# A change to a kernel

A Trainium2 kernel in raw Bass. Each change is traced through the code before it is run; then its result is given, and at the end why.

## The inputs

From the reference program:

~~~python
kernel_name = 'mk_gps_d1_gnn_r8_ea4e23'
~~~

The reference program's inputs, by name, type and shape:

~~~text
x: float32 [12500, 256]
src: int32 [212500]
dst: int32 [212500]
edge_weight: float32 [212500]
L0_gnn_weight: float32 [256, 256]
L0_mix_Wqkv: float32 [768, 256]
L0_mix_ln1_g: float32 [256]
L0_mix_ln1_b: float32 [256]
L0_mix_W1: float32 [256, 256]
L0_mix_b1: float32 [256]
L0_mix_W2: float32 [256, 256]
L0_mix_b2: float32 [256]
L0_mix_ln2_g: float32 [256]
L0_mix_ln2_b: float32 [256]
L0_ffn_attention_mask: float32 [8, 1, 1, 512]
L0_ffn_wr: float32 [256, 1]
L0_ffn_br: float32 [1]
L0_ffn_w1: float32 [256, 1024]
L0_ffn_b1: float32 [1024]
L0_ffn_w2: float32 [1024, 256]
L0_ffn_b2: float32 [256]
~~~

## The kernel

This version passes the check below. Parts that the changes do not touch are left out, as marked.

~~~python
import concourse.bass as bass
from concourse import mybir
from contextlib import ExitStack
import numpy as np
N, C, E, HEADS, HID, NQKV = 12500, 256, 212500, 8, 1024, 768
P = 128
CC = C // P
# ... lines 8 to 13 stand in the diff
KB = 4
EQ = -(-E // (BE * KB))
NB = EQ * KB
ET = NB * BT
EJ = ET // P
EPAD = ET * P
GS = 256
RW = C + 2
RG = 8
NGMAX = (EPAD + NT * (GS - 1)) // GS
NGROUPS = 1 + NGMAX + RG + 1
GJ = -(-NGROUPS // P)
G = 7
NG = NT // G
def gps_layer_kernel(nc, x, src, dst, edge_weight, gnn_w, wqkv, ln1_g, ln1_b, w1, b1, w2, b2,
                     ln2_g, ln2_b, wr, br, fw1, fb1, fw2, fb2, out):
    F32, BF16, F16, I32, U32 = (mybir.dt.float32, mybir.dt.bfloat16, mybir.dt.float16, mybir.dt.int32,
                                mybir.dt.uint32)
    ALU, ACT, AX = mybir.AluOpType, mybir.ActivationFunctionType, mybir.AxisListType
    ds = bass.ds
# ... lines 34 to 43 left out
    rows_d = nc.dram_tensor("sorted_rows", [NGROUPS * GS, RW], F32).ap()
    gb_d = nc.dram_tensor("group_bucket", [GJ * P], I32).ap()
    with ExitStack() as ctx:
        def sb(name, shape, dt=F32):
            return ctx.enter_context(nc.sbuf_tensor(name, shape, dt))
        def sem(name):
            return ctx.enter_context(nc.semaphore(name))
        acc = sb("acc", [P, NT * C])
# ... lines 52 to 56 left out
        fw2_s = tabs[:, CC * HID:2 * CC * HID].rearrange("p (k c) -> p k c", c=C)
# ... lines 58 to 63 left out
        vec = sb("vec", [P, 7, C])
        LN1G, LN1B, LN2G, LN2B, B2, FB2, WR = range(7)
        b1_c = sb("b1_c", [P, CC])
        fb1_c = sb("fb1_c", [P, HID // P])
        br_c = sb("br_c", [P, 1])
        ident = sb("ident", [P, P])
# ... lines 70 to 74 left out
        before = sb("before", [P, P], BF16)
        ones_b = sb("ones_b", [P, P], BF16)
        zeros_b = sb("zeros_b", [P, 512], BF16)
        onesf = sb("onesf", [P, P])
        lane = sb("lane", [P, 1])
        cols = sb("cols", [P, P])
# ... lines 81 to 84 left out
        rowbuf = sb("rowbuf", [P, KB * BT, RW])
        oht = sb("oht", [P, 2, BE])
        win = sb("win", [P, KB, C])
        ohb = sb("ohb", [P, KB, BT * NT], BF16)
        posf = sb("posf", [P, KB * BT])
        posu = sb("posu", [P, KB * BT], U32)
        dsg = sb("dsg", [P, BT], U32)
        scr = sb("scr", [P, BT * NT])
        node = sb("node", [P, 14 * C])
# ... lines 94 to 98 left out
        wts = sb("wts", [P, NT])
        wcol = sb("wcol", [P, G])
        mv = sb("mv", [P, NT, 2])
        rstd = sb("rstd", [P, NT])
        tk = sb("tk", [P, 8])
        tki = tk[:, :].bitcast(I32)
# ... lines 105 to 110 stand in the diff
        cntb = sb("cntb", [P, 3], BF16)
        def part(at, *shape, of=acc):
            n = int(np.prod(shape))
            ap = of[:, at:at + n]
            if len(shape) == 1:
                return ap
            if len(shape) == 2:
                return ap.rearrange("p (a b) -> p a b", a=shape[0])
            return ap.rearrange("p (a b c) -> p a b c", a=shape[0], b=shape[1])
        GC = G * C
        x_g = [part(s * GC, G, C) for s in range(2)]
        xnT_g = [part((2 + s) * GC, G, C) for s in range(2)]
        sup_g = [part((4 + s) * GC, G, C) for s in range(2)]
        raw0 = 6 * GC
        rsrc, rdst, rew, fbkt, floc, fdst = (part(raw0 + k * ET, ET) for k in range(6))
        rrel = part(raw0 + 6 * ET, KB * BE)
        wraw = part(0, 10, C)
        offs = part(raw0, 16, BT * NT)
        bcmp = part(raw0 + 7000, GJ, NT)
        beforef = part(raw0 + 8000, P)
        xnT_b = [part(k * C, C) for k in range(2)]
        eq, rq, qTb, ek, rk, kk = (part((2 + 2 * k) * C, 2, C) for k in range(6))
# ... lines 133 to 139 stand in the diff
        zrow = node[:, 0:2 * RW]
        padi = node[0:1, 600:600 + EPAD - E].bitcast(I32)
        pf_row = node[0:1, 1200:1200 + NT + RG - 1].bitcast(I32)
        last_dst = node[0:1, 1420:1421].bitcast(I32)
        padj = node[0:1, 1500:1500 + EPAD - E].bitcast(I32)
        gb_pj = node[:, 1400:1400 + GJ].bitcast(I32)
        ps = ctx.enter_context(nc.psum_tensor("ps", [P, 8, 512], F32))
        RANK, RELB, MSG, KVA, QPS, KVPS = 0, 1, 2, 4, 5, 6
        TPS, XTPS, HPS, YPS = 4, 6, 7, 6
        GRP = 4
        (padsrc, padded, w_in, raw_in, wraw_in, d0_in, iotas, consts, dstep, pstep) = (sem(n) for n in (
            "padsrc", "padded", "w_in", "raw_in", "wraw_in", "d0_in", "iotas", "consts", "dstep", "pstep"))
        (raw_ready, tab_mm, tab_read, viol_ready, viol_mm, flag_ready) = (sem(n) for n in (
            "raw_ready", "tab_mm", "tab_read", "viol_ready", "viol_mm", "flag_ready"))
        (hist_oh, hist_mm, base_ready, base_mm, meta_ready, gb_ready, gb_out, gb_in, cleared) = (sem(n) for n in (
            "hist_oh", "hist_mm", "base_ready", "base_mm", "meta_ready", "gb_ready", "gb_out", "gb_in", "cleared"))
        xg_in = [sem(f"xg_in{s}") for s in range(2)]
        xg_out = [sem(f"xg_out{s}") for s in range(2)]
        (xn_ready, tr_mm, xnT_ready, sup_mm, sup_ready) = (sem(n) for n in (
            "xn_ready", "tr_mm", "xnT_ready", "sup_mm", "sup_ready"))
        (oh_ready, rank_mm, rank_read, relb_mm, oht_ready, main_mm, row_ready, pos_ready, ws_ready) = (
            sem(n) for n in ("oh_ready", "rank_mm", "rank_read", "relb_mm", "oht_ready", "main_mm",
                             "row_ready", "pos_ready", "ws_ready"))
        win_in = [sem(f"win_in{k}") for k in range(KB)]
        scat = [sem(f"scattered{k}") for k in range(KB)]
        dsg_ready, gath = sem("dsg_ready"), sem("gathered")
        xnTb_in = [sem(f"xnTb_in{u}") for u in range(2)]
        (q_mm, kv_mm, elu_a, elu_v, kv_acc, q_out, kvb_ready) = (sem(n) for n in (
            "q_mm", "kv_mm", "elu_parts", "elu_done", "kv_acc", "q_out", "kvb_ready"))
        (qxn_in, x_in, t_mm, x1_ready, x1T_mm, x1T_ready, h_mm, h_ready, y_mm, mix_done) = (sem(n) for n in (
            "qxn_in", "x_in", "t_mm", "x1_ready", "x1T_mm", "x1T_ready", "h_mm", "h_ready", "y_mm", "mix_done"))
        abs_done = sem("abs_done")
        fw_in, last_in, t_read, xnb_read = (sem(n) for n in ("fw_in", "last_in", "t_read", "xnb_read"))
        passed = sem("passed")
        r_in = [sem(f"rows_in{k}") for k in range(KB)]
        (ohw_ready, grp_mm, acc_done, cnt_ready, cnt_mm, final_cnt, final_mm) = (sem(n) for n in (
            "ohw_ready", "grp_mm", "acc_done", "cnt_ready", "cnt_mm", "final_cnt", "final_mm"))
# ... lines 177 to 189 stand in the diff
        lanes = lambda d: d.rearrange("t p c -> p t c")
        xr = tiles_of(x[0:(NT - 1) * P, :])
# ... lines 192 to 198 stand in the diff
                at = (0, 6, 8)[k]
                sp.dma_start(wraw[:, at:at + n, :], a.rearrange("(k p) c -> p k c", p=P)).then_inc(wraw_in, 16)
            sp.dma_start(src_d[0:E], src).then_inc(padded, 16)
            sp.dma_start(dst_d[0:E], dst).then_inc(padded, 16)
            sp.dma_start(ew_d[0:E], edge_weight).then_inc(padded, 16)
            sp.wait_ge(padsrc, 2)
# ... lines 205 to 219 left out
            for k, v in enumerate((ln1_g, ln1_b, ln2_g, ln2_b, b2, fb2, wr.rearrange("a b -> (a b)"))):
                sp.dma_start(vec[:, k, :], v.partition_broadcast(P)).then_inc(w_in, 16)
# ... lines 222 to 225 left out
            sp.dma_start(br_c[:, :], br.partition_broadcast(P)).then_inc(w_in, 16)
            sp.wait_ge(tab_read, 6)
            def x_load(s, g):
                sp.dma_start(x_g[s][:, 0:G - 1, :], lanes(xr[ds(g * G, G - 1)])).then_inc(xg_in[s], 16)
                sp.dma_start(x_g[s][:, G - 1, :], x[ds((g * G + G - 1) * P, P), :]).then_inc(xg_in[s], 16)
            def x_load_last(s):
                sp.dma_start(x_g[s][:, 0:G - 1, :], lanes(xr[(NG - 1) * G:NT - 1])).then_inc(xg_in[s], 16)
                sp.dma_start(x_g[s][0:LASTROWS, G - 1, :], x[(NT - 1) * P:N, :]).then_inc(xg_in[s], 16)
            def stage_out(s, g):
                sp.wait_ge(xn_ready, G * (g + 1))
                sp.dma_start(lanes(tiles_of(xn_d)[ds(g * G, G)]), x_g[s]).then_inc(xg_out[s], 16)
                sp.wait_ge(xnT_ready, XNT0 + G * (g + 1))
                sp.dma_start(lanes(xnT_d[ds(g * G, G)]), xnT_g[s]).then_inc(xg_out[s], 16)
                sp.wait_ge(sup_ready, SUP0 + G * (g + 1))
                sp.dma_start(lanes(tiles_of(sup_d[0:NT * P])[ds(g * G, G)]), sup_g[s]).then_inc(xg_out[s], 16)
# ... lines 241 to 247 left out
            for s in range(2):
                stage_out(s, NG - 4 + s)
                sp.wait_ge(xg_out[s], 48 * (NG // 2 - 1))
# ... lines 251 to 261 left out
            for s in range(2):
                sp.wait_ge(xg_out[s], 48 * (NG // 2))
            sp.wait_ge(d0_in, 16)
            def window(i, k):
                b = KB * i + k
                sp.wait_ge(main_mm, 2 * b + 2)
                first = sp.value_load(d0_row[0:1, ds(b, 1)], min_val=0, max_val=N - 1)
                sp.dma_start(win[:, k, :], sup_d[ds(first, P), :]).then_inc(win_in[k], 16)
            def att_load(u, n):
                sp.dma_start(xnT_b[u], xnT_d[ds(n, 1)].rearrange("a p c -> (a p) c")).then_inc(xnTb_in[u], 16)
            def att_step(i, more):
                for k in range(KB):
                    if k == 3:
                        sp.wait_ge(elu_v, ELUV0 + 6 * i + 5)
                        sp.dma_start(lanes(qT_d[ds(2 * i, 2)]), qTb).then_inc(q_out, 16)
# ... lines 277 to 281 left out
                sp.sem_inc(q_free, 1)
# ... lines 283 to 291 left out
            def front_load(i):
                sp.dma_start(qTm, lanes(qT_d[ds(2 * i, 2)])).then_inc(qxn_in, 16)
                sp.dma_start(xnb, lanes(tiles_of(xn_d)[ds(2 * i, 2)])).then_inc(qxn_in, 16)
            def x_back(i, last=False):
                sp.dma_start(xb[:, 0, :], x[ds(2 * P * i, P), :]).then_inc(x_in, 16)
                if last:
                    sp.dma_start(xb[0:LASTROWS, 1, :], x[(NT - 1) * P:N, :]).then_inc(x_in, 16)
                else:
                    sp.dma_start(xb[:, 1, :], x[ds(2 * P * i + P, P), :]).then_inc(x_in, 16)
# ... lines 301 to 313 left out
            with sp.Fori(0, NT // 2 - 1) as i:
                mix_step(i)
            mix_step(NT // 2 - 1, front=False, last=True)
            with sp.Fori(2 * (NT // 2) + 1, EQ) as i:
# ... lines 318 to 322 left out
            sp.dma_start(fw1_s, fw1.rearrange("(k p) c -> p k c", p=P)).then_inc(fw_in, 16)
            sp.dma_start(fw2_s, fw2.rearrange("(k p) c -> p k c", p=P)).then_inc(fw_in, 16)
            steps = sp.value_load(meta[0:1, 1:2], min_val=1, max_val=NGMAX // RG + 1)
            with sp.Fori(0, steps) as i:
                for k in range(KB):
                    sp.wait_ge(grp_mm, RG * i + 2 * k + 2)
# ... lines 329 to 347 stand in the diff
            g.memset(zrow, 0.0).then_inc(padsrc, 1)
            g.memset(padi, NT * P - 1).then_inc(padsrc, 1)
            pool.wait_ge(last_in, 16)
            g.tensor_copy(padj, last_dst.to_broadcast([1, EPAD - E])).then_inc(padsrc, 1)
            g.iota(lane[:, :], [[0, 1]], base=0, channel_multiplier=1,
                   allow_small_or_imprecise_dtypes=True).then_inc(iotas, 1)
            g.iota(cols[:, :], [[1, P]], base=0, channel_multiplier=0,
                   allow_small_or_imprecise_dtypes=True).then_inc(iotas, 1)
            g.memset(zeros_b[:, :], 0.0).then_inc(iotas, 1)
            g.memset(ones_b[:, :], 1.0).then_inc(iotas, 1)
            g.memset(onesf[:, :], 1.0).then_inc(iotas, 1)
            g.memset(maskc[:, :], 1.0).then_inc(iotas, 1)
            g.memset(kvb[:, :, :], 0.0).then_inc(iotas, 1)
            g.iota(bits[:, :, :], [[2, 16], [0, 6]], base=0, channel_multiplier=0).then_inc(iotas, 1)
            pool.wait_ge(meta_ready, 1)
            with pool.Fori(0, NT + RG - 1) as i:
# ... lines 364 to 369 left out
            def scatter(i, k, first=False):
# ... lines 371 to 374 left out
                pool.sem_inc(passed, 1)
                with pool.If(wide > 0):
                    g.tensor_copy(dsg[:, :], dst_t[:, ds(BT * b, BT)]).then_inc(dsg_ready, 1)
                    pool.wait_ge(dsg_ready, b + 1)
                    pool.sem_inc(passed, 1)
                    for t in range(BT):
                        g.indirect_dma_start(rowbuf[:, BT * k + t, 0:C], None, sup_d,
                                             bass.IndirectOffsetOnAxis(dsg[:, t:t + 1], 0)).then_inc(gath, 16)
                    pool.wait_ge(gath, 16 * BT * (b + 1))
                    pool.sem_inc(passed, 1)
                for t in range(BT):
                    s = BT * k + t
                    g.indirect_dma_start(rows_d, bass.IndirectOffsetOnAxis(posu[:, s:s + 1], 0),
                                         rowbuf[:, s, :], None).then_inc(scat[k], 16)
                if not first:
                    pool.wait_ge(scat[(k - 1) % KB], 16 * BT * (i + (k > 0)))
                    pool.sem_inc(rows_left, 1)
            pool.sem_inc(rows_left, LEFT0)
            for k in range(KB):
                scatter(0, k, first=k == 0)
            with pool.Fori(1, EQ) as i:
                for k in range(KB):
                    scatter(i, k)
            pool.sem_inc(acc_done, ACC0)
# ... lines 399 to 401 left out
            with pool.Fori(0, steps) as i:
                for k in range(KB):
                    for h in range(2):
                        group = RG * i + 2 * k + h
                        at = pool.value_load(gb_row[0:1, ds(group + 1, 1)], min_val=0, max_val=(NT - 1) * C)
                        pool.wait_ge(sums_ready, SUM0 + KB * i + k + 1)
# ... lines 408 to 413 stand in the diff
            pe.sem_inc(main_mm, MAIN0)
            pe.sem_inc(rank_mm, RANK0)
            pe.sem_inc(kv_acc, KVACC0)
            pe.sem_inc(grp_mm, GRP0)
            pe.wait_ge(consts, 5)
            pe.wait_ge(iotas, 8)
            def blocks(job, items):
                if job >= 8:
                    pe.wait_ge(tab_read, job - 7)
                for k, a in enumerate(items):
                    last = tp(ps[:, job % 8, k * P:(k + 1) * P], a, ident[:, :])
                last.then_inc(tab_mm, 1)
            pe.wait_ge(wraw_in, 48)
            for job, (rows, c) in enumerate((([0, 1, 2, 3], 0), ([4, 5], 0), ([0, 1, 2, 3], 1), ([4, 5], 1))):
# ... lines 428 to 438 left out
            mm(ps[0:1, 3, 0:1], tk[0:EQ, 0:1], onesf[0:EQ, 0:1], start=True, stop=True).then_inc(viol_mm, 1)
            hist = ps[0:EQ, RANK, 0:BT * NT]
            mm(hist, zeros_b[:, 0:EQ], zeros_b[:, 0:BT * NT], start=True, stop=False)
            with pe.Fori(0, EQ) as i:
                for k in range(KB):
                    pe.wait_ge(hist_oh, KB * i + k + 1)
                    pe.sem_inc(passed, 1)
                    mm(hist, onecol[:, ds(EQ - 1 - i, EQ)], ohb[:, k, :], start=False, stop=False).then_inc(hist_mm, 1)
            mm(hist, zeros_b[:, 0:EQ], zeros_b[:, 0:BT * NT], start=False, stop=True).then_inc(hist_mm, 1)
            pe.wait_ge(base_ready, 1)
            mm(ps[:, 1, 0:BT * NT], onesf[0:EQ, :], offs[0:EQ, 1, :], start=True, stop=True)
            mm(ps[0:EQ, 2, 0:BT * NT], beforef[0:EQ, 0:EQ], offs[0:EQ, 1, :], start=True, stop=True).then_inc(base_mm, 1)
# ... lines 451 to 453 left out
            with pe.Fori(0, NG // 2) as i:
                for n in range(2 * G):
# ... lines 456 to 459 left out
                    for c in range(CC):
                        last = tp(ps[:, 4 + n % 2, c * P:(c + 1) * P], x_g[s][:, t, c * P:(c + 1) * P], ident[:, :])
                    last.then_inc(tr_mm, 1)
                    pe.wait_ge(xnT_ready, XNT0 + tile + 1)
                    pe.wait_ge(sup_ready, tile + 1)
                    for c in range(CC):
                        last = mm(ps[:, 6 + n % 2, 0:C], xnT_g[s][:, t, c * P:(c + 1) * P], gw_s[:, c, :],
                                  start=c == 0, stop=c == CC - 1)
                    last.then_inc(sup_mm, 1)
# ... lines 469 to 474 left out
            def ranks(i, k, more=True):
# ... lines 476 to 486 left out
                mm(rank, before[:, :], ohb[:, k, :], start=False, stop=True).then_inc(rank_mm, 1)
            def messages(i, k):
                b = KB * i + k
                pe.wait_ge(win_in[k], 16 * (i + 1))
                for h in range(2):
                    pe.wait_ge(row_ready, 2 * b + h + 1)
                    for t in range(2):
                        last = mm(ps[:, MSG + h, t * C:(t + 1) * C], oht[:, k % 2, (2 * h + t) * P:(2 * h + t + 1) * P],
                                  win[:, k, :], start=True, stop=True)
                    last.then_inc(main_mm, 1)
# ... lines 497 to 499 left out
            def qkv(i, u):
# ... lines 501 to 503 left out
                for m in range(CC):
                    for c in range(CC):
                        last = mm(ps[:, QPS, u * C + m * P:u * C + (m + 1) * P], wqkvT[:, c, m * P:(m + 1) * P],
                                  xnT_b[u][:, c * P:(c + 1) * P], start=c == 0, stop=c == CC - 1)
                last.then_inc(q_mm, 1)
                for c in range(CC):
                    last = mm(ps[:, KVPS + u, :], xnT_b[u][:, c * P:(c + 1) * P], wqkvT[:, c, C:3 * C],
                              start=c == 0, stop=c == CC - 1)
                last.then_inc(kv_mm, 1)
            def kv_sum(i, u):
# ... lines 514 to 516 left out
                for c in range(CC):
                    last = mm(ps[:, KVA, c * (P + 1):(c + 1) * (P + 1)], kk[:, u, c * P:(c + 1) * P],
                              vext[:, u, c, :], start=False, stop=False)
                last.then_inc(kv_acc, 1)
# ... lines 521 to 535 left out
            def attend(i):
                pe.wait_ge(qxn_in, 32 * (i + 1))
                pe.wait_ge(t_read, 2 * i + 2)
                for u in range(2):
                    for c in range(CC):
                        last = mm(ps[:, TPS + u, c * (P + 4):(c + 1) * (P + 4)], qTm[:, u, c * P:(c + 1) * P],
                                  kvb[:, c, :], start=True, stop=True)
                last.then_inc(t_mm, 1)
            def x1_transpose(i):
                pe.wait_ge(x1_ready, 2 * (i + 1))
                for c in range(CC):
                    for u in range(2):
                        last = tp(ps[:, XTPS, (2 * c + u) * P:(2 * c + u + 1) * P], x1[:, u, c * P:(c + 1) * P],
                                  ident[:, :])
                last.then_inc(x1T_mm, 1)
            def mlp_up(i):
                pe.wait_ge(x1T_ready, i + 1)
                for m in range(CC):
                    for c in range(CC):
                        last = mm(ps[:, HPS, m * C:(m + 1) * C], w1T[:, c, m * P:(m + 1) * P], x1T[:, c, :],
                                  start=c == 0, stop=c == CC - 1)
                last.then_inc(h_mm, 1)
            def mlp_down(i):
                pe.wait_ge(h_ready, 2 * (i + 1))
                for u in range(2):
# ... lines 561 to 563 left out
                    last = mm(ps[:, YPS, u * C:(u + 1) * C], onesf[0:1, :], vec[0:1, B2, :], start=False, stop=True)
                last.then_inc(y_mm, 1)
# ... lines 566 to 593 left out
            with pe.Fori(0, steps) as i:
                for k in range(KB):
                    pe.wait_ge(r_in[k], 16 * (i + 1))
                    pe.wait_ge(sums_ready, KB * i + k + 1)
                    for h in range(2):
                        grp = RG * i + 2 * k + h
                        for t in range(2):
                            pe.wait_ge(ohw_ready, 2 * grp + t + 1)
                            s = 2 * h + t
                            last = mm(ps[:, GRP + k, h * C:(h + 1) * C], oht[:, k % 2, s * P:(s + 1) * P],
                                      rowbuf[:, BT * k + s, 0:C], start=t == 0, stop=t == 1)
                        last.then_inc(grp_mm, 1)
            with pe.Fori(0, 16) as i:
                pe.wait_ge(cnt_ready, i + 1)
                mm(ps[:, 0, 0:3], ones_b[:, :], cntb[:, :], start=True, stop=True).then_inc(cnt_mm, 1)
            pe.wait_ge(final_cnt, 1)
# ... lines 610 to 624 stand in the diff
                    pe.wait_ge(fh_ready, 8 * i + m + 1)
                    for c in range(CC):
                        last = mm(ps[:, 2 + m % 2, 0:C], fw1_s[:, c, m * P:(m + 1) * P],
                                  x3T[:, s, c * 2 * P:(c + 1) * 2 * P], start=c == 0, stop=c == CC - 1)
# ... lines 629 to 648 stand in the diff
            act.sem_inc(xnT_ready, XNT0)
            act.sem_inc(sup_ready, SUP0)
            act.sem_inc(row_ready, ROW0)
            act.sem_inc(elu_a, ELUA0)
            act.sem_inc(x3T_ready, XT0)
            act.sem_inc(fh_ready, FH0)
            act.sem_inc(sums_ready, SUM0)
# ... lines 656 to 660 left out
            for job, o in enumerate(outs):
# ... lines 662 to 671 left out
            def rows(i, k):
                b = KB * i + k
                act.wait_ge(rows_left, b + 1)
# ... lines 675 to 679 left out
                A(rowbuf[:, BT * k:BT * (k + 1), C:RW], ws_t[:, ds(BT * b, BT), :], ACT.Copy).then_inc(ws_ready, 1)
            def elu_parts(i, u):
# ... lines 682 to 690 left out
                A(vext[:, u, :, 0:P], ps[:, KVPS + u, C:2 * C].rearrange("p (c f) -> p c f", c=CC), ACT.Copy,
                  scale=maskc[:, ds(n, 1)]).then_inc(elu_a, 1)
            act.wait_ge(consts, 5)
            for s in range(2):
                act.wait_ge(xg_out[s], 48 * (NG // 2))
# ... lines 696 to 703 left out
            def make_oht(i, k):
# ... lines 705 to 709 left out
                A(oht[:, k % 2, :], oht[:, k % 2, :], ACT.Relu, bias=one[:, :], scale=-1.0).then_inc(oht_ready, 1)
# ... lines 711 to 724 left out
            A(spare[:, :], one[:, :], ACT.Gelu).then_inc(passed, 1)
# ... lines 726 to 731 left out
            def ffn(i, s):
                act.wait_ge(x3T_mm, i + 1)
                A(x3T[:, s, :], ps[:, 0, :], ACT.Copy).then_inc(x3T_ready, 1)
                for m in range(HID // P):
                    act.wait_ge(fh_mm, 8 * i + m + 1)
                    A(fhT[:, s, m, :], ps[:, 2 + m % 2, 0:C], ACT.Gelu_apprx_tanh,
                      bias=fb1_c[:, m:m + 1]).then_inc(fh_ready, 1)
            act.wait_ge(mix_done, MIX0 + NT // 2)
            steps = act.value_load(meta[0:1, 1:2], min_val=1, max_val=NGMAX // RG + 1)
            with act.Fori(0, steps) as i:
                for k in range(KB):
                    act.wait_ge(grp_mm, GRP0 + RG * i + 2 * k + 2)
                    act.wait_ge(acc_done, RG * i + 2 * k + 2)
                    A(sums[:, k, :], ps[:, GRP + k, :], ACT.Copy).then_inc(sums_ready, 1)
# ... lines 746 to 757 stand in the diff
            chain = Chain(dve, dstep)
            v_link = chain.link
            def newton(var, y, t):
                v_link(v.tensor_scalar(t.bitcast(I32), var.bitcast(I32), 1, None, ALU.logical_shift_right))
                v_link(v.tensor_scalar(y.bitcast(I32), t.bitcast(I32), -1.0, 1597463007.0, ALU.mult, ALU.add))
                for _ in range(3):
                    v_link(v.scalar_tensor_tensor(t, y, -0.5, y, ALU.mult, ALU.mult))
                    v_link(v.tensor_tensor(t, t, var, ALU.mult))
                    v_link(v.scalar_tensor_tensor(y, t, 1.5, y, ALU.add, ALU.mult))
            dve.wait_ge(iotas, 8)
            v.tensor_scalar(ident[:, :], cols[:, :], lane[:, 0:1], None, ALU.is_equal).then_inc(consts, 1)
            v.tensor_scalar(ident_h[:, :], cols[:, :], lane[:, 0:1], None, ALU.is_equal).then_inc(consts, 1)
            v.tensor_scalar(ident_hi[:, :], cols[:, :], lane[:, 0:1], float(LOW), ALU.is_equal,
                            ALU.mult).then_inc(consts, 1)
            v.tensor_scalar(before[:, :], cols[:, :], lane[:, 0:1], None, ALU.is_gt).then_inc(consts, 1)
            v.tensor_scalar(maskc[:, NT - 1:NT], lane[:, 0:1], float(LASTROWS), None, ALU.is_lt).then_inc(consts, 1)
# ... lines 774 to 781 left out
            v.sem_inc(oht_ready, OHT0)
            v.sem_inc(elu_v, ELUV0)
            v.sem_inc(rank_read, RREAD0)
            v.sem_inc(mix_done, MIX0)
            v.sem_inc(t_read, TREAD0)
# ... lines 787 to 800 left out
            chain.wait()
# ... lines 802 to 822 left out
            v.sem_inc(base_ready, 1)
# ... lines 824 to 832 left out
            a, b_, d = cs, cs2, 1
            while d < NT:
                v_link(v.tensor_copy(b_[:, 0:d], a[:, 0:d]))
                v_link(v.tensor_tensor(b_[:, d:NT], a[:, d:NT], a[:, 0:NT - d], ALU.add))
                a, b_, d = b_, a, 2 * d
# ... lines 838 to 842 left out
            first, fpart = offs[0:EQ, 9, :].bitcast(I32), offs[0:EQ, 10, :].bitcast(I32)
# ... lines 844 to 854 left out
            v.sem_inc(meta_ready, 1)
# ... lines 856 to 891 left out
            def edges(i, k, more=True, oht_made=False):
# ... lines 893 to 898 left out
                for t in range(BT):
                    q = slice(t * NT, (t + 1) * NT)
                    v.tensor_tensor_reduce(out=scr[:, q], in0=ps[:, RANK, q], in1=ohb[:, k, q], scale=1.0, scalar=0.0,
                                           op0=ALU.mult, op1=ALU.add,
                                           accum_out=posf[:, BT * k + t:BT * k + t + 1]).then_inc(rank_read, 1)
# ... lines 904 to 940 left out
            v.sem_inc(kvb_ready, 1)
            dve.wait_ge(w_in, 16 * 12)
            dve.wait_ge(q_out, 16 * (NT // 2))
            def norm_stats(a, src2):
                for u in range(2):
                    chain.inc(v.bn_stats(stats[:, a + u, :], src2[:, u, :]))
                chain.wait()
                dve.sem_inc(passed, 1)
                for u in range(2):
                    chain.inc(v.bn_aggr(mvs[:, a + u, :], stats[:, a + u, :]))
                chain.wait()
# ... lines 952 to 954 left out
            def norm_apply(a, src2, out2, g_, b_, done):
# ... lines 956 to 958 left out
                chain.wait()
# ... lines 960 to 963 left out
            def attention(i):
# ... lines 965 to 969 left out
                chain.wait()
                v_link(v.reciprocal(rz[:, :], rz[:, :]))
                for u in range(2):
                    v.tensor_tensor(
                        tmp[:, u, :].rearrange("p (c h d) -> p c h d", c=CC, d=32),
                        den[:, u, :, 0:P].rearrange("p c (h d) -> p c h d", d=32),
                        rz[:, 8 * u:8 * u + 8].rearrange("p (c h) -> p c h", c=CC).unsqueeze(3).to_broadcast(
                            [P, CC, 4, 32]), ALU.mult).then_inc(t_read, 1)
                dve.wait_ge(t_read, TREAD0 + 2 * (i + 1))
                v.tensor_tensor(tmp, tmp, xnb, ALU.add).then_inc(xnb_read, 1)
# ... lines 980 to 988 left out
            def second_norm(i):
                norm_apply(BACK, y2, y2, LN2G, LN2B, chain.inc)
                chain.wait()
                dve.wait_ge(x_in, 32 * (i + 1))
                v.tensor_tensor(acc[:, ds(2 * C * i, 2 * C)].rearrange("p (u c) -> p u c", u=2), y2, xb,
                                ALU.add).then_inc(mix_done, 1)
# ... lines 995 to 1022 left out
            with dve.Fori(0, steps) as i:
                for k in range(KB):
                    dve.wait_ge(r_in[k], 16 * (i + 1))
                    dve.wait_ge(grp_mm, RG * i + 2 * k + 6)
                    for s in range(BT):
                        r = BT * k + s
                        v.tensor_scalar(oht[:, k % 2, s * P:(s + 1) * P], cols[:, :], rowbuf[:, r, C + 1:C + 2],
                                        rowbuf[:, r, C:C + 1], ALU.is_equal, ALU.mult).then_inc(ohw_ready, 1)
            dve.wait_ge(acc_done, ACC0 + RG * steps)
            dve.sem_inc(passed, 1)
            with dve.Fori(0, NG) as i:
                chain.enter(i, 2 * G + 1)
                for t in range(G):
                    chain.inc(v.bn_stats(stats[:, t, :], acc[:, ds(i * GC + t * C, C)]))
                chain.wait()
                dve.sem_inc(passed, 1)
                for t in range(G):
                    chain.inc(v.bn_aggr(mvs[:, t, :], stats[:, t, :]))
                chain.wait()
                v_link(v.tensor_copy(mv[:, ds(G * i, G), :], mvs[:, :, :]))
            chain.leave(NG)
            v_link(v.tensor_scalar(newt[:, 1, :], mv[:, :, 1], EPS_LN, None, ALU.add))
            newton(newt[:, 1, :], rstd[:, :], newt[:, 0, :])
# ... lines 1046 to 1071 stand in the diff
                v_link(v.tensor_tensor(thr, c, sign, ALU.bitwise_xor))
            with dve.Fori(0, 16) as i:
                chain.enter(i, 12)
                pair = bits[:, ds(15 - i, 1), 0:3].rearrange("p a k -> p (a k)")
                turn = bits[:, ds(15 - i, 1), 3:6].rearrange("p a k -> p (a k)")
                v_link(v.tensor_tensor(candi[:, 0, :], key.to_broadcast([P, 3]), pair, ALU.bitwise_or))
                decode(candi[:, 0, :], candi[:, 1, :], candi[:, 2, :])
                for k in range(3):
                    chain.inc(v.tensor_scalar(hits[:, k, :], wm, cands[:, 2, k:k + 1], None, ALU.is_ge))
                chain.wait()
                with nc.allow_low_precision("counts below 128"):
                    v.tensor_reduce(cntb[:, :], hits, AX.X, ALU.add).then_inc(cnt_ready, 1)
                dve.wait_ge(cnt_mm, i + 1)
                v_link(v.tensor_scalar(candi[:, 3, :], ps[:, 0, 0:3], float(KEEP), -1.0, ALU.is_ge, ALU.mult))
                v_link(v.tensor_tensor(candi[:, 3, :], candi[:, 3, :], turn, ALU.bitwise_and))
                for k in range(3):
                    v_link(v.tensor_tensor(key, key, candi[:, 3, k:k + 1], ALU.bitwise_xor))
            chain.leave(16)
            decode(key, taken, tki[:, 3:4])
            gt, eqm = ohb[:, 0, 0:NT], ohb[:, 1, 0:NT]
            v_link(v.tensor_scalar(gt, wm, tk[:, 3:4], None, ALU.is_gt))
            v.tensor_scalar(eqm, wm, tk[:, 3:4], None, ALU.is_equal).then_inc(final_cnt, 1)
# ... lines 1094 to 1140 stand in the diff
    def inc(self, ins):
        ins.then_inc(self.sem, 1)
        self.n += 1
    def enter(self, i, per):
        self.before, self.n, self.i, self.per = self.n, 0, i, per
    def leave(self, count):
        assert self.n == self.per, (self.n, self.per)
        self.n, self.i = self.before + count * self.per, None
    def wait(self):
        at = self.n if self.i is None else self.before + self.i * self.per + self.n
        self.eng.wait_ge(self.sem, at)
    def link(self, ins):
        self.inc(ins)
        self.wait()
# ... lines 1155 to 1172 left out
~~~

## The check

Each version is built for the chip and then run in the instruction-level simulator with its race detector on. The run must end, and the outputs must be finite and agree with the reference within bounds. A version can fail by a data race, a semaphore race, a deadlock, NaN or inf, wrong values, a read of memory that it has not written, or a refusal by the build. The simulator fills memory that was never written with NaN and refuses most reads of bytes that still belong to an earlier tile.

## Change 1, to the kernel above

~~~diff
--- before.py
+++ after.py
@@ -8,6 +8,7 @@
 NT = (N + P - 1) // P
 LASTROWS = N - (NT - 1) * P
 KEEP = max(1, int(0.5 * N)) - 1
+FP = -(-KEEP // (2 * P))
 EPS_LN, EPS_ATTN = 1e-5, 1e-6
 BT = 4
 BE = BT * P
@@ -105,6 +106,9 @@
         minus_lane = sb("minus_lane", [P, 1])
         one = sb("one", [P, 1])
         spare = sb("spare", [P, 1])
+        idx = sb("idx", [P, NT])
+        place = sb("place", [P, NT])
+        idu = sb("idu", [P, 2, 2], U32)
         bits = sb("bits", [P, 16, 6], I32)
         cands = sb("cands", [P, 4, 3])
         candi = cands[:, :, :].bitcast(I32)
@@ -133,7 +137,10 @@
         vext = part(14 * C, 2, CC, P + 1)
         qTm, xnb, xb, tmp, x1, x1T, hT = (part(2 * C * k, 2, C, of=node) for k in range(7))
         sums = part(0, KB, 2 * C, of=node)
-        x3, x3T, fo = (part(4 * C * k, 2, 2 * C, of=node) for k in range(3))
+        x3 = [part(s * GC, GC, of=node) for s in range(2)]
+        prod = rowbuf[:, :, :].rearrange("p a b -> p (a b)")[:, 0:GC]
+        x3T, fo, base, fy = (part(4 * C * k, 2, 2 * C) for k in range(4))
+        xc = [part(16 * C + s * 2 * RW, 2, RW) for s in range(2)]
         y2 = wqkvT[:, 0, 0:2 * C].rearrange("p (u c) -> p u c", u=2)
         fhT = rowbuf[:, :, :].rearrange("p a b -> p (a b)")[:, 0:2 * 8 * 2 * P].rearrange(
             "p (s m r) -> p s m r", s=2, m=HID // P)
@@ -177,13 +184,19 @@
         (x3_ready, x3T_mm, x3T_ready, fh_mm, fh_ready, fy_mm, o_ready) = (sem(n) for n in (
             "x3_ready", "x3T_mm", "x3T_ready", "fh_mm", "fh_ready", "fy_mm", "o_ready"))
         sums_ready = sem("sums_ready")
-        o_out, q_free, fo_free, rows_left = (sem(n) for n in ("o_out", "q_free", "fo_free", "rows_left"))
+        q_free, rows_left = sem("q_free"), sem("rows_left")
+        (routed, rows_ready, base_out, base_free, take_ready, take_mm, sel_ready, sel_left, idu_ready, base_in,
+         fo_out, fo_free) = (sem(n) for n in (
+             "routed", "rows_ready", "base_out", "base_free", "take_ready", "take_mm", "sel_ready", "sel_left",
+             "idu_ready", "base_in", "fo_out", "fo_free"))
+        sel_out = [sem(f"sel_out{s}") for s in range(2)]
+        xc_in = [sem(f"xc_in{s}") for s in range(2)]
         MAIN0, ROW0, OHT0, RANK0, RREAD0, MIX0 = 2 * KB, 2, 1, 1, 1, 1
         ELUA0, ELUV0, KVACC0 = 10, 6, 2
         XNT0, SUP0 = 2, 2
         GRP0, SUM0, ACC0 = 2 * KB, KB, 2 * KB
         XT0, FH0 = 1, 2
-        TREAD0, QFREE0, FO0, LEFT0 = 2, 1, 2, KB
+        TREAD0, QFREE0, FO0, LEFT0, BASE0, SEL0 = 2, 1, 2, KB, 2, 2
         TAB = 16 + 6
         block = ctx.enter_context(nc.Block())
         tiles_of = lambda d: d.rearrange("(t p) c -> t p c", p=P)
@@ -192,7 +205,7 @@
         @block.sync
         def _(sp):
             sp.sem_inc(q_free, QFREE0)
-            sp.sem_inc(fo_free, FO0)
+            sp.sem_inc(base_free, BASE0)
             row = lambda d: d.rearrange("(a b) -> a b", a=1)
             sp.dma_start(last_dst, row(dst[E - 1:E])).then_inc(last_in, 16)
             for k, (a, n) in enumerate(((wqkv, 6), (w1, 2), (w2, 2))):
@@ -329,19 +342,35 @@
                     sp.dma_start(rowbuf[:, k * BT:(k + 1) * BT, :].rearrange("p (g k) f -> p g (k f)", g=2),
                                  rows_d[ds((RG * i + 2 * k + 1) * GS, 2 * GS), :].rearrange(
                                      "(g p k) f -> p g (k f)", g=2, p=P)).then_inc(r_in[k], 16)
-            def out_store(i, s):
-                sp.wait_ge(o_ready, i + 1)
-                sp.dma_start(lanes(tiles_of(out[0:(NT - 1) * P, :])[ds(2 * i, 2)]),
-                             fo[:, s, :].rearrange("p (u c) -> p u c", u=2)).then_inc(o_out, 16)
-                sp.wait_ge(o_out, 16 * (i + 1))
-                sp.sem_inc(fo_free, 1)
-            with sp.Fori(0, NT // 4) as i:
-                out_store(2 * i, 0)
-                out_store(2 * i + 1, 1)
-            sp.wait_ge(o_ready, NT // 2)
-            sp.dma_start(out[(NT - 2) * P:(NT - 1) * P, :], fo[:, 0, 0:C]).then_inc(o_out, 16)
-            sp.dma_start(out[(NT - 1) * P:N, :], fo[0:LASTROWS, 0, C:2 * C]).then_inc(o_out, 16)
-            sp.wait_ge(o_out, 16 * 2 * (NT // 4) + 32)
+            def base_store(g, s, last=False):
+                sp.wait_ge(rows_ready, g + 1)
+                rows_ = x3[s].rearrange("p (t c) -> p t c", t=G)
+                if last:
+                    sp.dma_start(lanes(tiles_of(out[(NT - G) * P:(NT - 1) * P, :])), rows_[:, 0:G - 1, :]).then_inc(
+                        base_out, 16)
+                    sp.dma_start(out[(NT - 1) * P:N, :], rows_[0:LASTROWS, G - 1, :]).then_inc(base_out, 16)
+                else:
+                    sp.dma_start(lanes(tiles_of(out[0:(NT - 1) * P, :])[ds(G * g, G)]), rows_).then_inc(base_out, 16)
+                    sp.wait_ge(base_out, 16 * (g + 1))
+                    sp.sem_inc(base_free, 1)
+            with sp.Fori(0, NG // 2 - 1) as i:
+                for s in range(2):
+                    base_store(2 * i + s, s)
+            base_store(NG - 2, 0)
+            base_store(NG - 1, 1, last=True)
+            def served_load(i, s):
+                sp.dma_start(xc[s], rows_d[ds(2 * P * i, 2 * P), :].rearrange("(u p) f -> p u f", p=P)).then_inc(
+                    xc_in[s], 16)
+            for s in range(2):
+                sp.wait_ge(sel_out[s], 16 * G * (NG // 2))
+            for s in range(2):
+                served_load(s, s)
+            with sp.Fori(0, FP // 2 - 1) as i:
+                for s in range(2):
+                    sp.wait_ge(o_ready, 2 * (2 * i + s + 1))
+                    served_load(2 * i + s + 2, s)
+            sp.wait_ge(o_ready, 2 * (FP - 2))
+            served_load(FP - 1, 0)
         @block.gpsimd
         def _(pool):
             g = nc.gpsimd
@@ -408,6 +437,48 @@
                         pool.wait_ge(acc_done, ACC0 + group)
                         g.tensor_tensor(acc[:, ds(at, C)], acc[:, ds(at, C)], sums[:, k, h * C:(h + 1) * C],
                                         ALU.add).then_inc(acc_done, 1)
+            with pool.Fori(0, NG // 2) as i:
+                for s in range(2):
+                    pool.wait_ge(routed, 2 * i + s + 1)
+                    g.tensor_tensor(x3[s], x3[s], acc[:, ds((2 * i + s) * GC, GC)], ALU.add).then_inc(rows_ready, 1)
+            def sort_rows(i, s, first=False):
+                pool.wait_ge(sel_ready, (G + 3) * (2 * i + s + 1))
+                pool.sem_inc(passed, 1)
+                for t in range(G):
+                    g.indirect_dma_start(rows_d, bass.IndirectOffsetOnAxis(posu[:, s * G + t:s * G + t + 1], 0),
+                                         rowbuf[:, s * G + t, :], None).then_inc(sel_out[s], 16)
+                if not first:
+                    pool.wait_ge(sel_out[1 - s], 16 * G * (i + s))
+                    pool.sem_inc(sel_left, 1)
+            pool.sem_inc(sel_left, SEL0)
+            pool.sem_inc(fo_free, FO0)
+            sort_rows(0, 0, first=True)
+            sort_rows(0, 1)
+            with pool.Fori(1, NG // 2) as i:
+                for s in range(2):
+                    sort_rows(i, s)
+            def base_fetch(i, s):
+                pool.wait_ge(idu_ready, i + 1)
+                pool.sem_inc(passed, 1)
+                for u in range(2):
+                    g.indirect_dma_start(base[:, s, u * C:(u + 1) * C], None, out,
+                                         bass.IndirectOffsetOnAxis(idu[:, s, u:u + 1], 0)).then_inc(base_in, 16)
+            def rows_out(i, s):
+                pool.wait_ge(o_ready, 2 * (i + 1))
+                pool.sem_inc(passed, 1)
+                for u in range(2):
+                    g.indirect_dma_start(out, bass.IndirectOffsetOnAxis(idu[:, s, u:u + 1], 0),
+                                         fo[:, s, u * C:(u + 1) * C], None).then_inc(fo_out, 16)
+                pool.wait_ge(fo_out, 32 * (i + 1))
+                pool.sem_inc(fo_free, 1)
+            pool.wait_ge(base_out, 16 * (NG + 1))
+            base_fetch(0, 0)
+            with pool.Fori(0, FP // 2) as i:
+                for s in range(2):
+                    base_fetch(2 * i + s + 1, 1 - s)
+                    rows_out(2 * i + s, s)
+            rows_out(FP - 1, 0)
+            pool.wait_ge(fo_out, 32 * FP)
         @block.tensor
         def _(pe):
             mm, tp = nc.tensor.matmul, nc.tensor.transpose
@@ -610,15 +681,18 @@
             mm(ps[:, 0, 0:NT], ones_b[:, :], ohb[:, 0, 0:NT], start=True, stop=True)
             mm(ps[:, 1, 0:NT], ones_b[:, :], ohb[:, 1, 0:NT], start=True, stop=True)
             mm(ps[:, 2, 0:NT], before[:, :], ohb[:, 1, 0:NT], start=True, stop=True).then_inc(final_mm, 1)
+            pe.wait_ge(take_ready, 1)
+            mm(ps[:, 3, 0:NT], ones_b[:, :], ohb[:, 2, 0:NT], start=True, stop=True)
+            mm(ps[:, 3, NT:2 * NT], before[:, :], ohb[:, 2, 0:NT], start=True, stop=True).then_inc(take_mm, 1)
             pe.wait_ge(fw_in, 32)
-            pe.wait_ge(x3_ready, 1)
-            def ffn(i, s, first=False):
-                pe.wait_ge(x3_ready, 2 * (i + 1))
+            pe.wait_ge(sel_ready, G + 3)
+            def ffn(i, s, turn, first=False):
+                pe.wait_ge(xc_in[s], 16 * (turn + 1))
                 pe.wait_ge(x3T_ready, i + 1)
                 for c in range(CC):
                     for u in range(2):
-                        last = tp(ps[:, 0, (2 * c + u) * P:(2 * c + u + 1) * P],
-                                  x3[:, s, u * C + c * P:u * C + (c + 1) * P], ident[:, :])
+                        last = tp(ps[:, 0, (2 * c + u) * P:(2 * c + u + 1) * P], xc[s][:, u, c * P:(c + 1) * P],
+                                  ident[:, :])
                 last.then_inc(x3T_mm, 1)
                 pe.wait_ge(x3T_ready, XT0 + i + 1)
                 for m in range(HID // P):
@@ -629,20 +703,18 @@
                     last.then_inc(fh_mm, 1)
                 pe.wait_ge(fh_ready, FH0 + 8 * (i + 1))
                 if not first:
-                    pe.wait_ge(o_ready, i - 1)
+                    pe.wait_ge(o_ready, 2 * (i - 1))
                 for u in range(2):
                     for m in range(HID // P):
-                        mm(ps[:, 4 + s, u * C:(u + 1) * C], fhT[:, s, m, u * P:(u + 1) * P], fw2_s[:, m, :],
-                           start=m == 0, stop=False)
-                    last = mm(ps[:, 4 + s, u * C:(u + 1) * C], onesf[0:1, :], vec[0:1, FB2, :], start=False,
-                              stop=True)
+                        last = mm(ps[:, 4 + s, u * C:(u + 1) * C], fhT[:, s, m, u * P:(u + 1) * P], fw2_s[:, m, :],
+                                  start=m == 0, stop=m == HID // P - 1)
                 last.then_inc(fy_mm, 1)
-            ffn(0, 0, first=True)
-            ffn(1, 1, first=True)
-            with pe.Fori(1, NT // 4) as i:
-                ffn(2 * i, 0)
-                ffn(2 * i + 1, 1)
-            ffn(NT // 2 - 1, 0)
+            ffn(0, 0, 0, first=True)
+            ffn(1, 1, 0, first=True)
+            with pe.Fori(1, FP // 2) as i:
+                ffn(2 * i, 0, i)
+                ffn(2 * i + 1, 1, i)
+            ffn(FP - 1, 0, FP // 2)
         @block.scalar
         def _(act):
             A = nc.scalar.activation
@@ -746,12 +818,12 @@
             act.wait_ge(grp_mm, GRP0 + RG * steps)
             ffn(0, 0)
             ffn(1, 1)
-            with act.Fori(1, NT // 4) as i:
+            with act.Fori(1, FP // 2) as i:
                 for s in range(2):
                     act.wait_ge(fy_mm, 2 * i + s - 1)
                     ffn(2 * i + s, s)
-            act.wait_ge(fy_mm, NT // 2 - 2)
-            ffn(NT // 2 - 1, 0)
+            act.wait_ge(fy_mm, FP - 2)
+            ffn(FP - 1, 0)
         @block.vector
         def _(dve):
             v = nc.vector
@@ -1046,26 +1118,30 @@
             def normed(out, col, tile):
                 return v.tensor_scalar(out, acc[:, ds(col, C)], mv[:, ds(tile, 1), 0], rstd[:, ds(tile, 1)],
                                        ALU.subtract, ALU.mult)
-            with dve.Fori(0, NG) as i:
-                chain.enter(i, 2 * G + 1)
-                for t in range(G):
-                    chain.inc(normed(node[:, t * C:(t + 1) * C], i * GC + t * C, G * i + t))
-                chain.wait()
-                for t in range(G):
-                    chain.inc(v.tensor_tensor_reduce(out=node[:, (G + t) * C:(G + t + 1) * C],
-                                                     in0=node[:, t * C:(t + 1) * C], in1=vec[:, WR, :], scale=1.0,
-                                                     scalar=0.0, op0=ALU.mult, op1=ALU.add,
-                                                     accum_out=wcol[:, t:t + 1]))
-                chain.wait()
-                v_link(v.tensor_scalar(wts[:, ds(G * i, G)], wcol[:, :], br_c[:, 0:1], None, ALU.add))
-            chain.leave(NG)
+            with dve.Fori(0, NG // 2) as i:
+                chain.enter(i, 2 * (2 * G + 1))
+                for s in range(2):
+                    n = 2 * i + s
+                    dve.wait_ge(base_free, n + 1)
+                    for t in range(G):
+                        chain.inc(normed(x3[s][:, t * C:(t + 1) * C], n * GC + t * C, G * n + t))
+                    chain.wait()
+                    for t in range(G):
+                        chain.inc(v.tensor_tensor_reduce(out=prod[:, t * C:(t + 1) * C],
+                                                         in0=x3[s][:, t * C:(t + 1) * C], in1=vec[:, WR, :],
+                                                         scale=1.0, scalar=0.0, op0=ALU.mult, op1=ALU.add,
+                                                         accum_out=wcol[:, t:t + 1]))
+                    chain.wait()
+                    v.sem_inc(routed, 1)
+                    v_link(v.tensor_scalar(wts[:, ds(G * n, G)], wcol[:, :], br_c[:, 0:1], None, ALU.add))
+            chain.leave(NG // 2)
             wm, pen, hit = scr[:, 0:NT], scr[:, NT:2 * NT], scr[:, 2 * NT:3 * NT]
             v_link(v.tensor_scalar(pen, maskc[:, :], -1.0, 3.0e38, ALU.add, ALU.mult))
             v_link(v.tensor_tensor(wm, wts[:, :], maskc[:, :], ALU.mult))
             v_link(v.tensor_tensor(wm, wm, pen, ALU.add))
             key, taken = tki[:, 0:1], tki[:, 1:2]
             v_link(v.memset(key, 0))
-            hits = node[:, 0:3 * NT].rearrange("p (k n) -> p k n", k=3)
+            hits = prod[:, 0:3 * NT].rearrange("p (k n) -> p k n", k=3)
             def decode(c, sign, thr):
                 v_link(v.tensor_scalar(sign, c, 31, None, ALU.arith_shift_right))
                 v_link(v.tensor_scalar(sign, sign, -1, SIGN, ALU.bitwise_xor, ALU.bitwise_or))
@@ -1094,47 +1170,65 @@
             dve.wait_ge(final_mm, 1)
             v_link(v.tensor_reduce(tk[:, 4:5], ps[:, 0, 0:NT], AX.X, ALU.add))
             v_link(v.tensor_scalar(tk[:, 4:5], tk[:, 4:5], -1.0, float(KEEP), ALU.mult, ALU.add))
-            a, b_, d = scr[:, NT:2 * NT], scr[:, 2 * NT:3 * NT], 1
+            def prefix(total, low, e0):
+                a, b_, d = scr[:, NT:2 * NT], scr[:, 2 * NT:3 * NT], 1
+                v_link(v.tensor_copy(e0, total))
+                v_link(v.tensor_copy(a, e0))
+                while d < NT:
+                    v_link(v.tensor_copy(b_[:, 0:d], a[:, 0:d]))
+                    v_link(v.tensor_tensor(b_[:, d:NT], a[:, d:NT], a[:, 0:NT - d], ALU.add))
+                    a, b_, d = b_, a, 2 * d
+                v_link(v.tensor_tensor(a, a, e0, ALU.subtract))
+                v_link(v.tensor_tensor(a, a, low, ALU.add))
+                return a, b_
             e0 = scr[:, 3 * NT:4 * NT]
-            v_link(v.tensor_copy(e0, ps[:, 1, 0:NT]))
-            v_link(v.tensor_copy(a, e0))
-            while d < NT:
-                v_link(v.tensor_copy(b_[:, 0:d], a[:, 0:d]))
-                v_link(v.tensor_tensor(b_[:, d:NT], a[:, d:NT], a[:, 0:NT - d], ALU.add))
-                a, b_, d = b_, a, 2 * d
-            v_link(v.tensor_tensor(a, a, e0, ALU.subtract))
-            v_link(v.tensor_tensor(a, a, ps[:, 2, 0:NT], ALU.add))
+            a, _ = prefix(ps[:, 1, 0:NT], ps[:, 2, 0:NT], e0)
             v_link(v.tensor_scalar(a, a, tk[:, 4:5], None, ALU.is_lt))
             v_link(v.tensor_tensor(a, a, eqm, ALU.mult))
             v_link(v.tensor_tensor(a, a, gt, ALU.add))
             v_link(v.tensor_tensor(wts[:, :], wts[:, :], a, ALU.mult))
-            def ffn_in(i, s):
-                for u in range(2):
-                    normed(x3[:, s, u * C:(u + 1) * C], 2 * i * C + u * C, 2 * i + u).then_inc(x3_ready, 1)
+            take, other = ohb[:, 2, 0:NT], scr[:, 0:NT]
+            v_link(v.tensor_copy(take, a))
+            v.sem_inc(take_ready, 1)
+            v_link(v.tensor_scalar(other, a, -1.0, 1.0, ALU.mult, ALU.add))
+            v_link(v.tensor_scalar(idx[:, :], cols[:, 0:NT], float(P), lane[:, 0:1], ALU.mult, ALU.add))
+            dve.wait_ge(take_mm, 1)
+            a, b_ = prefix(ps[:, 3, 0:NT], ps[:, 3, NT:2 * NT], e0)
+            v_link(v.scalar_tensor_tensor(b_, a, -2.0, idx[:, :], ALU.mult, ALU.add))
+            v_link(v.scalar_tensor_tensor(b_, b_, float(KEEP), other, ALU.add, ALU.mult))
+            v_link(v.tensor_tensor(place[:, :], a, b_, ALU.add))
+            with dve.Fori(0, NG // 2) as i:
+                for s in range(2):
+                    n = 2 * i + s
+                    dve.wait_ge(sel_left, n + 1)
+                    for t in range(G):
+                        normed(rowbuf[:, s * G + t, 0:C], n * GC + t * C, G * n + t).then_inc(sel_ready, 1)
+                    for k, col in enumerate((wts, idx)):
+                        v.tensor_copy(rowbuf[:, s * G:(s + 1) * G, C + k], col[:, ds(G * n, G)]).then_inc(sel_ready, 1)
+                    v.tensor_copy(posu[:, s * G:(s + 1) * G], place[:, ds(G * n, G)]).then_inc(sel_ready, 1)
+            def numbers(i, s, turn):
+                dve.wait_ge(fo_free, i + 1)
+                dve.wait_ge(xc_in[s], 16 * (turn + 1))
+                v.tensor_copy(idu[:, s, :], xc[s][:, :, C + 1]).then_inc(idu_ready, 1)
             def ffn_out(i, s):
                 dve.wait_ge(fy_mm, i + 1)
-                dve.wait_ge(x3_ready, 2 * (i + 1))
+                v_link(v.tensor_tensor(fy[:, s, :].rearrange("p (u c) -> p u c", u=2),
+                                       ps[:, 4 + s, :].rearrange("p (u c) -> p u c", u=2),
+                                       vec[:, FB2:FB2 + 1, :].to_broadcast([P, 2, C]), ALU.add))
+                dve.wait_ge(base_in, 32 * (i + 1))
                 for u in range(2):
-                    chain.inc(v.scalar_tensor_tensor(fo[:, s, u * C:(u + 1) * C], ps[:, 4 + s, u * C:(u + 1) * C],
-                                                     wts[:, ds(2 * i + u, 1)], x3[:, s, u * C:(u + 1) * C],
-                                                     ALU.mult, ALU.add))
-                chain.wait()
-                v.tensor_tensor(fo[:, s, :], fo[:, s, :], acc[:, ds(2 * i * C, 2 * C)], ALU.add).then_inc(o_ready, 1)
-            def ffn_step(i, then):
-                for s in range(2):
-                    dve.wait_ge(fo_free, 2 * i + s + 1)
-                    ffn_out(2 * i + s, s)
-                    if s < then:
-                        ffn_in(2 * i + 2 + s, s)
-            ffn_in(0, 0)
-            ffn_in(1, 1)
-            with dve.Fori(0, NT // 4 - 1) as i:
-                chain.enter(i, 4)
-                ffn_step(i, 2)
-            chain.leave(NT // 4 - 1)
-            ffn_step(NT // 4 - 1, 1)
-            dve.wait_ge(fo_free, 2 * (NT // 4) + 1)
-            ffn_out(NT // 2 - 1, 0)
+                    q = slice(u * C, (u + 1) * C)
+                    v.scalar_tensor_tensor(fo[:, s, q], fy[:, s, q], xc[s][:, u, C:C + 1], base[:, s, q],
+                                           ALU.mult, ALU.add).then_inc(o_ready, 1)
+            numbers(0, 0, 0)
+            with dve.Fori(0, FP // 2) as i:
+                chain.enter(i, 2)
+                numbers(2 * i + 1, 1, i)
+                ffn_out(2 * i, 0)
+                numbers(2 * i + 2, 0, i + 1)
+                ffn_out(2 * i + 1, 1)
+            chain.leave(FP // 2)
+            ffn_out(FP - 1, 0)
 class Chain:
     def __init__(self, eng, sem):
         self.eng, self.sem, self.n, self.i = eng, sem, 0, None
~~~

### Trace

1. The diff, hunk by hunk.
   - `FP` is added. `KEEP` = 6250 - 1 = 6249, so `FP` = 25.
   - `idx`, `place` and `idu` are new SBUF tensors, about 800 bytes per partition.
   - `x3` becomes two halves of `node`, and `prod` is a view of `rowbuf`. `x3T`, `fo`, `base`, `fy` and `xc` lie in `acc` columns 0 to 5127.
   - New semaphores appear. `sel_out` and `xc_in` have one per slot; `base_in`, `fo_out`, `base_out` and others are single.
   - The sync queue stores base rows to `out`, then loads sorted rows into `xc`.
   - The Pool queue adds `acc` into `x3`, scatters rows into `rows_d`, gathers base rows from `out`, and scatters results to `out`.
   - The PE adds two matmuls in bank 3 and runs the FFN on 25 tiles instead of 49. ACT bounds follow.
   - The DVE routes, ranks, fills `rowbuf`, writes `idu`, and combines.

2. Base store. NT = 98, G = 7, NG = 14, GC = 1792; the `x3` slots are `node` 0:1792 and 1792:3584. Could the DVE overwrite a slot still being stored? `base_free` starts at 2, and trip n = 2 needs 3, which the sync queue adds after `sp.wait_ge(base_out, 16 * (g + 1))` with g = 0. The in-place Pool add waits for `routed`, raised after `chain.wait()` on the reductions that read `x3`. The end value is 16*13 + 32 = 240 = 16*(NG+1), matching Pool's wait. The last store covers tiles 91 to 96 plus 84 rows. Chain count per trip: 2*(7+7+1) = 30, as entered.

3. `prod` and `hits` in `rowbuf`. The last users are the group matmuls and the DVE one-hots. `dve.wait_ge(acc_done, ACC0 + RG * steps)` stands before this and follows `sums_ready` and `grp_mm`. The same wait covers `sums` in `node`.

4. Rank. `prefix` swaps seven times (d = 1 to 64), so `a` ends in `scr` slot 2. `take` and `other` are derived from it before the second call rewrites the slot. A taken row gets `a`; another gets a + (idx - 2a + 6249) = 6249 + (idx - a). That is a permutation of 0..12543. The first 6400 places hold every taken row and 151 others with weight 0, so their output is just the base row.

5. Bank 3. Both new matmuls use `start=True` on disjoint columns and accumulate nothing further, so clearing the bits loses nothing. The DVE reads after `take_mm`. FFN writes to banks 0 to 3 come after `pe.wait_ge(sel_ready, G + 3)`, which the DVE reaches only after both prefixes. Each copy or add reads one PSUM input.

6. Sort. `sel_left` starts at 2. n = 0 and 1 go through; n = 2 needs 3, which comes after `sort_rows(0, 1)` has waited `sel_out[0]` >= 112. `sort_rows(1, 0)` waits `sel_out[1]` >= 112 and allows n = 3. Each threshold is the total of everything issued on that slot's semaphore so far. The ending is 784 per slot, which the sync queue awaits. Since `xc` is loaded only then, `fhT` over `rowbuf` and `x3T`, `fo`, `base`, `fy` over `acc` start after the last readers of those bytes.

7. FFN tiles. `served_load(2)` waits `o_ready` >= 2; tile 24 waits 46, after tile 22. Readers of `xc[s]` (PE transposes, `numbers`, the weight scalar) precede those increments. `xc_in[0]` receives 13 loads; the last turn 12 waits for 208. The PE waits `o_ready` >= 2(i-1) before rewriting bank 4+s. No count disagrees.

8. Deadlock question. Pool: fetch 0, fetch 1 (needs `idu_ready` 2), rows_out 0 (needs `o_ready` 2), fetch 2 (needs `idu_ready` 3). DVE: numbers 0, numbers 1 (`fo_free` >= 2, initially met), ffn_out 0, numbers 2 (`fo_free` >= 3, after rows_out 0), ffn_out 1. Each wait precedes what depends on it, and the last trip ends with tile 24. No cycle.

9. `base_in`. Writers: `base[:, s, u * C:(u + 1) * C], None, out,` with `.then_inc(base_in, 16)`, two gathers per tile. Reader: `dve.wait_ge(base_in, 32 * (i + 1))`. Can gathers of two tiles be in flight together?
   - For tile 0, Pool issues `base_fetch(0, 0)` and goes straight to `base_fetch(1, 1)`, whose only wait is `idu_ready` >= 2.
   - That increment comes from `numbers(1, 1, 0)`, which runs before `ffn_out(0, 0)` and needs only `xc_in[1]` and `fo_free` 2. Neither depends on fetch 0 having landed.
   - So four gathers may be outstanding when the DVE waits for 32. The count can be made of, say, 24 from fetch 0 and 8 from fetch 1.

10. Does queue order close it? The Trainium skill's DMA page says a DMA's sixteen engines finish independently, and that when two DMAs in flight share one semaphore a threshold wait can pass before the earlier has fully landed; it asks for one semaphore per in-flight slot. Being on one Pool queue therefore does not show that a count of 32 is fetch 0's.
    - Fetch 2 is issued after rows_out 0, which needs `o_ready` 2.
    - Only the last tile has no later fetch. The suspicion holds.

11. Remaining places. `fo_out` is waited to its full total before Pool continues, so it is sound. `base_fetch(1)` may read `out` while `rows_out(0)` writes it, but the rows are distinct because `place` is a permutation. `base[1-s]` is refilled only after the previous `rows_out` saw `o_ready`. `fy[s]` is rewritten after `numbers` waited for `fo_free`. `idu[s]` is rewritten after the scatter that uses it completed.

12. Weighing. Arithmetic, bounds, slots and other waits close. The open fault is `base_in`: its wait for tile 0 can be met by increments of tile 1's gathers, with a stale read of `base` behind it. The program order exposes it in the first trip, so a semaphore race report is the expected first failure. A data race on `base` is the same fault's second face.

Verdict before the run: it fails with a semaphore race (chance of passing: 13 in 100).

### Result

The version failed with a semaphore race.

~~~text
SemaphoreRace: DVE (I-6385) waits for semaphore $208 base_in >= 32, which can be met by Pool (I-1765) (incremented it to 16), Pool (I-1768) (incremented it to 32) and also by Pool (I-1782) (incremented it to 48), Pool (I-1785) (incremented it to 64): on hardware the wait may pass after either.
~~~

## Trying a fix

Steps 9 and 10 found this fault. The message's Pool increments to 16 and 32 fit tile 0's two gathers, those to 48 and 64 tile 1's, and the DVE wait for `base_in` >= 32 can count either pair. One repair is one semaphore per `base` slot, counted per turn.

~~~diff
--- before.py
+++ after.py
@@ -186,8 +186,9 @@
         sums_ready = sem("sums_ready")
         q_free, rows_left = sem("q_free"), sem("rows_left")
-        (routed, rows_ready, base_out, base_free, take_ready, take_mm, sel_ready, sel_left, idu_ready, base_in,
+        (routed, rows_ready, base_out, base_free, take_ready, take_mm, sel_ready, sel_left, idu_ready,
          fo_out, fo_free) = (sem(n) for n in (
              "routed", "rows_ready", "base_out", "base_free", "take_ready", "take_mm", "sel_ready", "sel_left",
-             "idu_ready", "base_in", "fo_out", "fo_free"))
+             "idu_ready", "fo_out", "fo_free"))
+        base_in = [sem(f"base_in{s}") for s in range(2)]
         sel_out = [sem(f"sel_out{s}") for s in range(2)]
         xc_in = [sem(f"xc_in{s}") for s in range(2)]
@@ -463,5 +464,5 @@
                 for u in range(2):
                     g.indirect_dma_start(base[:, s, u * C:(u + 1) * C], None, out,
-                                         bass.IndirectOffsetOnAxis(idu[:, s, u:u + 1], 0)).then_inc(base_in, 16)
+                                         bass.IndirectOffsetOnAxis(idu[:, s, u:u + 1], 0)).then_inc(base_in[s], 16)
             def rows_out(i, s):
                 pool.wait_ge(o_ready, 2 * (i + 1))
@@ -1211,10 +1212,10 @@
                 dve.wait_ge(xc_in[s], 16 * (turn + 1))
                 v.tensor_copy(idu[:, s, :], xc[s][:, :, C + 1]).then_inc(idu_ready, 1)
-            def ffn_out(i, s):
+            def ffn_out(i, s, turn):
                 dve.wait_ge(fy_mm, i + 1)
                 v_link(v.tensor_tensor(fy[:, s, :].rearrange("p (u c) -> p u c", u=2),
                                        ps[:, 4 + s, :].rearrange("p (u c) -> p u c", u=2),
                                        vec[:, FB2:FB2 + 1, :].to_broadcast([P, 2, C]), ALU.add))
-                dve.wait_ge(base_in, 32 * (i + 1))
+                dve.wait_ge(base_in[s], 32 * (turn + 1))
                 for u in range(2):
                     q = slice(u * C, (u + 1) * C)
@@ -1225,9 +1226,9 @@
                 chain.enter(i, 2)
                 numbers(2 * i + 1, 1, i)
-                ffn_out(2 * i, 0)
+                ffn_out(2 * i, 0, i)
                 numbers(2 * i + 2, 0, i + 1)
-                ffn_out(2 * i + 1, 1)
+                ffn_out(2 * i + 1, 1, i)
             chain.leave(FP // 2)
-            ffn_out(FP - 1, 0)
+            ffn_out(FP - 1, 0, FP // 2)
 class Chain:
     def __init__(self, eng, sem):
~~~

Fetch 2 on slot 0 follows `rows_out(0, 0)`, whose `o_ready` wait follows the DVE's wait on `base_in[0]`; slot 1 is alike. An increment not counted is thus ordered after the wait. Slot 0 receives 13 fetches, 416 in all, which turn 12 awaits; slot 1 receives 12, or 384. One more semaphore is needed. The main risk is a fault hidden so far, such as how the detector treats the gathers from `out` beside scatters to other rows. Chance of passing: 80 in 100.

The patched version passed the check.

The pass confirms that per-slot counting removes the reported race and that the turn counts end correctly; the patched version was not run on a chip. The patch cures the fault: each slot's next fetch follows the wait that covers the previous one. Both slots' gathers may still be in flight together, so the prefetch is kept and nothing is given up. The printed lines show no other place to mend.

## Why change 1 failed

The deciding rule comes from the Trainium skill's DMA page, and the check enforces it: a DMA's engines finish independently, so a threshold on a semaphore shared by DMAs in flight can pass early. Before the change nothing was gathered here: the DVE added its own `x3` and `acc`. A chip could be harmed too, by that page: `base` could be read before its rows landed (not run).

The trace in hindsight. The trace's forecast was right; steps 9 and 10 decided it. One false step: step 8's "the last trip ends with tile 24". With `FP // 2` = 12, the last DVE trip ends with `ffn_out` of tile 23, and tile 24 is finished after the loop by the `ffn_out` call for `FP - 1`; the finding that no cycle exists is unaffected. The second face named in step 12, a data race on `base`, was not reported for the patched version. Its pass also supports, in the simulator, the closings of steps 2 to 8 and 11 apart from that slip.

To carry over. When a change prefetches double-buffered data by DMA, check every increment that the wait on the current slot does not count. It is safe if it is ordered after that wait, or after the increments that the wait counts. If it is ordered after neither, a shared cumulative semaphore does not identify which fetch landed. Two ways out are to give each slot its own semaphore, as here, or to issue the next fetch only after the current one has landed, which gives up their overlap.
